# Retention, gated matrix-memory attention and expert-choice mixture over eight batches

A Trainium2 kernel in raw Bass, and a series of changes to it. Each change is traced through the code, then its result is given.

Five engine programs run in parallel, and run_pipeline gives each the same sequence of steps: step n does retention, norm and gates for batch n, attention heads for batch n - 1, and norms and routing for batch n - 2. Each Steps object lists step names in issue order, and at(name, b) turns a name and a batch into a semaphore count to wait for. x2, qT, kz, va and bfs have two slots chosen by batch parity, while PSUM is split by bank into Tb, Sb, Bb, Pb and Wb. The queue of sp loads inputs, and stores each finished x2 slot into x2_d and acc_d. After the pipeline the engines pick tokens per expert, pool gathers and scatters rows, and a last pass normalizes the result.

## The inputs

The reference program's inputs, by name, type and shape:

~~~text
x: float32 [8, 512, 512]
ctx_1024: float32 [8, 512, 512]
L0_attn_decay_logit: float32 [512]
L0_attn_W: float32 [512, 512]
L0_attn_b: float32 [512]
L0_attn_conv_w: float32 [512, 1, 5]
L0_attn_conv_b: float32 [512]
L0_xattn_igate_w: float32 [8, 1536]
L0_xattn_igate_b: float32 [8]
L0_xattn_fgate_w: float32 [8, 1536]
L0_xattn_fgate_b: float32 [8]
L0_xattn_ln_scale: float32 [512]
L0_ffn_r1_w: float32 [256, 518]
L0_ffn_r1_b: float32 [256]
L0_ffn_r2_w: float32 [32, 256]
L0_ffn_w_up: float32 [32, 2048, 512]
L0_ffn_w_down: float32 [32, 512, 1024]
L0_ffn_a_up: float32 [16, 256, 512]
L0_ffn_a_down: float32 [16, 512, 128]
~~~

## The kernel

This version passes the check below. Parts that the changes do not touch are left out, as marked.

~~~python
from contextlib import ExitStack
import concourse.bass as bass
from concourse import mybir
F32 = mybir.dt.float32
BF16 = mybir.dt.bfloat16
I32 = mybir.dt.int32
U32 = mybir.dt.uint32
ALU = mybir.AluOpType
ACT = mybir.ActivationFunctionType
AX = mybir.AxisListType
P = 128
NB, T, D = 8, 512, 512
C = D // P
TB = T // P
NT = NB * TB
TAPS, PAD = 5, 2
NH, DH = 8, 64
NE, NG = 32, 16
RH = D // 2
RM = RH // P
INTER, AINT = 1024, 128
J = INTER // P
CAP = int(1.25 * NB * T / NE)
CAP2 = CAP - P
NTOK = NB * T
NSTAT = 6
GATE = 40
VW = DH + 1
PVN = 96
LN_EPS, CELL_EPS, SPARSE, A_SCALE = 1e-5, 1e-6, 1e-6, 0.05
AFTER = [512, 896, 1152]
AFTERW = [384, 256, 128]
SCW = 1280
MAXBIT = 29
# ... lines 35 to 41 left out
    def line(self, per, k=0):
        fixed = self.off * per + k
        return fixed if isinstance(self.t, int) else self.t * per + fixed
    def landed(self, dmas=1):
        fixed = 16 * dmas * (self.off // 2 + 1)
        return fixed if isinstance(self.t, int) else self.t * (8 * dmas) + fixed
# ... lines 48 to 55 left out
    def at(self, name, b):
        per = len(self.names)
        return self.sem, b.line(per, self.lead * per + self.index[name] + 1)
# ... lines 59 to 79 left out
def run_pipeline(eng, step):
    full = dict(a=True, s=True, r=True, x1=True, x2=True)
    step(Batch(0, 0), **full | dict(s=False, r=False))
    step(Batch(0, 1), **full | dict(r=False))
    with eng.Fori(0, (NB - 4) // 2) as i:
        t = i * 2
        for p in range(2):
            step(Batch(t, 2 + p), **full)
    step(Batch(0, NB - 2), **full | dict(x2=False))
    step(Batch(0, NB - 1), **full | dict(x1=False, x2=False))
    step(Batch(0, NB), **full | dict(a=False, x1=False, x2=False))
    step(Batch(0, NB + 1), **full | dict(a=False, s=False, x1=False, x2=False))
# ... lines 92 to 100 left out
def decoder_kernel(nc, xT_d, kT_d, v_d, decay_d, WT_d, b_d, cw_d, cb_d, wi_d, wf_d, ib_d, fb_d, ln_d,
                   r1x_d, r1s_d, r1b_d, r2_d, wup_d, wdn_d, aup_d, adn_d, out_d):
    x2_d = nc.dram_tensor("x2_rows", (NTOK + CAP, D), F32, kind="Internal").ap()
    acc_d = nc.dram_tensor("acc_rows", (NTOK + CAP, D), F32, kind="Internal").ap()
    ctx = ExitStack()
    with ctx:
        def sem(name):
            return ctx.enter_context(nc.semaphore(name))
        every = {e: [] for e in ("tensor", "vector", "scalar", "pool")}
        def steps(name, names, lead=3):
            p = Steps(sem(name), names, lead)
            every[name.split("_")[-1]].append(p)
            return p
# ... lines 114 to 119 left out
        ROOM = 51520
        arena = ctx.enter_context(nc.sbuf_tensor("arena", [P, ROOM], F32))
        keep_t = ctx.enter_context(nc.sbuf_tensor("keep", [P, 1684], F32))
        bank = [ctx.enter_context(nc.psum_tensor(f"bank{i}", [P, 512], F32)) for i in range(8)]
# ... lines 124 to 141 left out
        WT = room.take(C, D)
# ... lines 143 to 157 left out
        ST = room.take(C, T)
# ... lines 159 to 164 left out
        ND = 3
# ... lines 166 to 211 left out
        Tb = bank[2]
        Sb = bank[3:5]
        Bb = bank[5]
        Pb = bank[6:8]
        ld_c = sem("ld_consts")
        ld_x = sem("ld_x")
        ld_k = sem("ld_k")
        ld_z = [sem(f"ld_kz{i}") for i in range(2)]
        ld_v = [sem(f"ld_v{i}") for i in range(2)]
        st_x2 = sem("st_x2")
        st_acc = sem("st_acc")
        st_dum = sem("st_dummy_rows")
        cs_v = steps("const_vector", ["zero", "misc", "dec1", "dec2", "gkv", "tap"], 0)
        cs_a = steps("const_scalar", ["dec"], 0)
        cs_p = steps("const_pool", ["ident0", "ident"] + [f"sel{q}" for q in range(4)] + ["iota"], 0)
        re_a = steps("ret_scalar", [x for c in range(C) for x in (f"u{c}", f"cv{c}")])
        re_v = steps("ret_vector", [x for c in range(C) for x in
                                    [f"scan{c}"] + [f"tap{k}_{c}" for k in range(TAPS - 1)]])
        re_t = steps("ret_tensor", [f"w{tb}" for tb in range(TB)])
        n1_a = steps("ln1_scalar", [f"raw{tb}" for tb in range(TB)])
        n1_v = steps("ln1_vector", [f"bn{tb}" for tb in range(TB)] + ["aggr"] + [f"out{tb}" for tb in range(TB)])
        n1_p = steps("ln1_pool", ["eps", "rstd"])
        qt_t = steps("qT_tensor", [f"t{tb}" for tb in range(TB)])
        qt_a = steps("qT_scalar", [f"q{tb}" for tb in range(TB)])
        ga_t = steps("gate_tensor", ["gates", "cols"])
        ga_a = steps("gate_scalar", ["ig", "fx", "exp", "log", "hi", "m0", "mid", "gcol", "ng", "en"])
        ga_v = steps("gate_vector", ["abs", "min", "logf", "cum", "g", "max", "neg", "r1", "lo"])
        bc_t = steps("max_tensor", [f"bc{h}" for h in range(NH)])
        at_t = steps("att_tensor", [f"s{h}_{i}" for h in range(NH) for i in range(3)])
        pv_t = steps("pv_tensor", [f"pv{h}" for h in range(NH)])
        at_a = steps("att_scalar", [x for h in range(NH) for x in (f"relu{h}", f"exp{h}")])
        at_p = steps("att_pool", [f"mask{h}" for h in range(NH)])
        at_v = steps("att_vector", [f"mul{h}_{i}" for h in range(NH) for i in range(3)])
        ev_v = steps("ev_vector", [x for h in range(NH) for x in (f"neg{h}", f"den{h}", f"eps{h}", f"rec{h}", f"out{h}")])
# ... lines 246 to 308 left out
        NSEL = MAXBIT + 1
# ... lines 310 to 331 left out
        is_p = steps("scatterindex_pool", ["copy"])
        ld_f = [sem(f"ld_fin{i}") for i in range(2)]
        st_f = [sem(f"st_fin{i}") for i in range(2)]
        fi_v = steps("fin_vector", ["bn", "aggr", "out"], 2)
        fi_p = steps("fin_pool", ["eps", "rstd"], 2)
        NCONST = 18
        block = ctx.enter_context(nc.Block())
        @block.sync
        def _(sp):
            sp.wait_ge(*cs_v.at("misc", b0))
            for dst, src in ((WT, WT_d), (wgq[:, :, 0:NH], wi_d[:, 0:C]), (wgk[:, :, 0:NH], wi_d[:, C:2 * C]),
                             (wgv[:, :, 0:NH], wi_d[:, 2 * C:]), (wgq[:, :, 32:GATE], wf_d[:, 0:C]),
                             (wgk[:, :, 32:GATE], wf_d[:, C:2 * C]), (wgv[:, :, 32:GATE], wf_d[:, 2 * C:]),
                             (gbias[0:NH], ib_d), (gbias[32:GATE], fb_d), (a_dec, decay_d), (cw, cw_d),
                             (cb, cb_d), (rb, b_d), (lns, ln_d.to_broadcast([P, D])), (r1x, r1x_d),
                             (r1s[0:NSTAT], r1s_d), (r1b, r1b_d), (r2, r2_d)):
                sp.dma_start(dst, src).then_inc(ld_c, 16)
            def load_x(b):
                sp.wait_ge(*re_v.at(f"tap{TAPS - 2}_{C - 1}", b - 1))
                sp.dma_start(xc, xT_d[b.line(1)]).then_inc(ld_x, 16)
            def load_context(b):
                sp.wait_ge(*ga_t.at("gates", b - 1))
                sp.dma_start(kT, kT_d[b.line(1)]).then_inc(ld_k, 16)
                sp.wait_ge(*pv_t.at(f"pv{NH - 1}", b - 2))
                for r in range(2):
                    half = slice(r * DH, (r + 1) * DH)
                    sp.dma_start(kz[b.slot][half, r], kT_d[b.line(1), half]).then_inc(ld_z[b.slot], 16)
                for tb in range(TB):
                    dst = va[b.slot][:, tb, 0:NH * VW].rearrange("p (h w) -> p h w", h=NH)[:, :, 0:DH]
                    sp.dma_start(dst, v_d[b.line(1), :, tb]).then_inc(ld_v[b.slot], 16)
            def store_x2(b):
                sp.wait_ge(*l2_v.at(f"out{TB - 1}", b))
                for rows, done in ((x2_d, st_x2), (acc_d, st_acc)):
                    dst = rows[0:NTOK].rearrange("(n a p) d -> n p a d", a=TB, p=P)[b.line(1)]
                    sp.dma_start(dst, x2[b.slot]).then_inc(done, 16)
            def step(n, a, s, r, x1, x2):
                if r:
                    store_x2(n - 2)
                if a:
                    load_context(n)
                if x2:
                    load_x(n + 2)
            load_x(b0)
            for rows in (x2_d, acc_d):
                sp.dma_start(rows[NTOK:NTOK + P], zeros).then_inc(st_dum, 16)
                sp.dma_start(rows[NTOK + P:], zeros[0:CAP2]).then_inc(st_dum, 16)
            load_x(b0 + 1)
            run_pipeline(sp, step)
            sp.wait_ge(*ro_v.at("save", bl))
            sp.wait_ge(*ro_t.at("lg", bl))
            sp.wait_ge(st_x2, 16 * NB)
            sp.wait_ge(st_acc, 16 * NB)
            def load_expert(e, pair):
                s = e.slot
                sp.wait_ge(*up_t.at(f"up{J - 1}", e - 2))
                sp.dma_start(wu[s], wup_d[e.line(1)]).then_inc(ld_wu[s], 16)
                sp.wait_ge(*up_t.at(f"up{J}", e - 2))
                sp.dma_start(au[s], aup_d[pair]).then_inc(ld_au[s], 16)
                sp.wait_ge(*dn_t.at("d1", e - 2))
                sp.dma_start(wd[s], wdn_d[e.line(1)]).then_inc(ld_wd[s], 16)
                sp.dma_start(ad[s], adn_d[pair]).then_inc(ld_ad[s], 16)
            for p in range(2):
# ... lines 394 to 401 left out
            def store_fin(b):
                sp.wait_ge(*fi_v.at("out", b))
                dst = out_d[b.line(1)].rearrange("(a p) d -> p a d", p=P)
                sp.dma_start(dst, fin[b.slot]).then_inc(st_f[b.slot], 16)
            sp.wait_ge(st_y, 32 * NE)
            load_fin(Batch(0, 0))
            load_fin(Batch(0, 1))
            with sp.Fori(0, (NB - 2) // 2) as i:
                t = i * 2
                for p in range(2):
                    b = Batch(t, p)
                    store_fin(b)
                    sp.wait_ge(st_f[p], b.landed())
                    load_fin(b + 2)
            for p in range(2):
# ... lines 417 to 420 left out
        def _(pe):
# ... lines 422 to 424 left out
            pe.wait_ge(*cs_v.at("gkv", b0))
            def broadcast_max(b, h):
                if h == 0:
                    pe.wait_ge(*ga_v.at("lo", b))
                    pe.wait_ge(*ga_a.at("mid", b))
                    pe.wait_ge(*at_a.at(f"exp{NH - 1}", b - 1))
                else:
                    pe.wait_ge(*at_a.at(f"exp{h - 1}", b))
                pe.matmul(Bb[:, :], sel[:, h, :], bfs[b.slot], start=True, stop=True).then_inc(bc_t(f"bc{h}"), 1)
            def retention(b, tb):
                pe.wait_ge(*re_v.at(f"tap{TAPS - 2}_{C - 1}", b))
                w = Wb[tb % 2]
                if tb < 2:
                    pe.wait_ge(*qt_a.at(f"q{tb + 2}", b - 1))
                    pe.wait_ge(*ro_a.at(f"h{tb}", b - 3))
                else:
                    pe.wait_ge(*n1_a.at(f"raw{tb - 2}", b))
                rows = slice(tb * P, (tb + 1) * P)
                for c in range(C):
                    pe.matmul(w[:, :], ST[:, c, rows], WT[:, c, :], start=(c == 0), stop=False)
                for c in range(C):
                    m = pe.matmul(w[:, c * P:(c + 1) * P], cv[:, c, rows], ident, start=False, stop=(c == C - 1))
                m.then_inc(re_t(f"w{tb}"), 1)
            def queries(b):
                for tb in range(TB):
                    w = Wb[tb % 2]
                    pe.wait_ge(*n1_v.at(f"out{tb}", b))
                    if tb >= 2:
                        pe.wait_ge(*qt_a.at(f"q{tb - 2}", b))
                    else:
                        pe.wait_ge(*ro_a.at(f"x{tb + 2}", b - 2))
                    for c in range(C):
                        m = pe.transpose(w[:, c * P:(c + 1) * P], x1[b.slot][:, tb, c * P:(c + 1) * P], ident)
                    m.then_inc(qt_t(f"t{tb}"), 1)
            def gates(b):
                pe.wait_ge(*qt_a.at(f"q{TB - 1}", b))
                pe.wait_ge(ld_k, b.line(16, 16))
                pe.wait_ge(*ga_a.at("gcol", b - 1))
                for c in range(C):
                    pe.matmul(Tb[0:GATE, :], wgq[:, c, :], qT[b.slot][:, c, :], start=(c == 0), stop=False)
                for c in range(C):
                    m = pe.matmul(Tb[0:GATE, :], wgk[:, c, :], kT[:, c, :], start=False, stop=(c == C - 1))
                m.then_inc(ga_t("gates"), 1)
            def gate_columns(b):
                pe.wait_ge(*ga_v.at("neg", b))
                pe.wait_ge(*ro_a.at("lg", b - 2))
                hold(pe)
                for tb in range(TB):
                    m = pe.transpose(Tb[:, tb * GATE:(tb + 1) * GATE], gm[0:GATE, tb * P:(tb + 1) * P],
                                     ident[0:GATE, 0:GATE])
                m.then_inc(ga_t("cols"), 1)
            def scores(b, h, chunks):
                if (h, chunks[0]) == (0, 0):
                    pe.wait_ge(ld_z[b.slot], b.landed(2))
                own = [(tb * P, P, tb, tb) for tb in range(TB)]
                rest = [(AFTER[tb] - AFTER[min(tb, 1)], AFTERW[tb], tb, tb + 1) for tb in range(TB - 1)]
                for i in chunks:
                    parts = (own, rest[:1], rest[1:])[i]
                    k = 3 * h + i
                    if k >= 2:
                        pe.wait_ge(*at_v.at(f"mul{(k - 2) // 3}_{(k - 2) % 3}", b))
                    else:
                        pe.wait_ge(*at_v.at(f"mul{NH - 1}_{1 + k}", b - 1))
                    for at, n, tb, q in parts:
                        m = pe.matmul(Sb[k % 2][:, at:at + n], kz[b.slot][:, h % 2, h // 2, tb * P:(tb + 1) * P],
                                      qT[b.slot][:, h // 2, q * P:q * P + n], start=True, stop=True)
                    m.then_inc(at_t(f"s{h}_{i}"), 1)
            def values(b, h):
                if h == 0:
                    pe.wait_ge(ld_v[b.slot], b.landed(TB))
                pe.wait_ge(*at_v.at(f"mul{h}_2", b))
                if h >= 2:
                    pe.wait_ge(*ev_v.at(f"out{h - 2}", b))
                else:
                    pe.wait_ge(*ev_v.at(f"out{NH - 2 + h}", b - 1))
                for sb in range(TB):
                    for tb in range(sb + 1):
                        at = tb * P if sb == tb else AFTER[tb] + (sb - tb - 1) * P
                        m = pe.matmul(Pb[h % 2][:, sb * PVN:(sb + 1) * PVN], Dm[h % ND][:, at:at + P],
                                      va[b.slot][:, tb, h * VW:h * VW + PVN], start=(tb == 0), stop=(tb == sb))
                m.then_inc(pv_t(f"pv{h}"), 1)
            def router_in(b, before):
                for tb in range(TB):
# ... lines 508 to 513 left out
                    else:
                        pe.wait_ge(*ro_a.at(f"h{tb}", b - 1))
                        pe.wait_ge(*qt_a.at(f"q{tb + 2}", bl))
                    for c in range(C):
                        m = pe.transpose(w[:, c * P:(c + 1) * P], x2[b.slot][:, tb, c * P:(c + 1) * P], ident)
                    m.then_inc(ro_t(f"x{tb}"), 1)
            def router_stats(b, before):
# ... lines 521 to 523 left out
                else:
                    pe.wait_ge(*ga_a.at("gcol", bl))
                    pe.wait_ge(*ro_a.at("lg", b - 1))
                for tb in range(TB):
                    m = pe.transpose(Tb[0:NSTAT, tb * P:(tb + 1) * P], st6[:, tb, :], ident)
                m.then_inc(ro_t("st"), 1)
            def router_hidden(b, k, before):
                pe.wait_ge(*ro_a.at(f"x{TB - 1}", b))
                if before:
                    pe.wait_ge(*qt_a.at(f"q{k + 2}", b + 2))
                for c in range(C):
                    pe.matmul(Wb[k][:, :], r1x[:, c, k * P:(k + 1) * P], x2T[:, c, :], start=(c == 0), stop=False)
                pe.wait_ge(*ro_a.at("st", b))
                pe.matmul(Wb[k][:, :], r1s[:, k * P:(k + 1) * P], stT, start=False, stop=True)\
                    .then_inc(ro_t(f"h{k}"), 1)
            def router_logits(b):
                pe.wait_ge(*ro_a.at("h1", b))
                for tb in range(TB):
                    for k in range(RM):
                        m = pe.matmul(Tb[:, tb * NE:(tb + 1) * NE], hg[:, k, tb * P:(tb + 1) * P], r2[:, k, :],
                                      start=(k == 0), stop=(k == RM - 1))
                m.then_inc(ro_t("lg"), 1)
            def step(n, a, s, r, x1, x2):
                if s:
                    scores(n - 1, 0, (0, 1))
                for h in range(NH):
                    if s:
                        if h + 2 < NH:
                            broadcast_max(n - 1, h + 2)
                        scores(n - 1, h, (2,))
                        if h + 1 < NH:
                            scores(n - 1, h + 1, (0, 1))
                    if a:
                        if h in (1, 2):
                            retention(n, 2 * h - 2)
                            retention(n, 2 * h - 1)
                        if h == 4:
                            queries(n)
                            gates(n)
                    if r:
                        if h == 3:
                            router_in(n - 2, a)
                        if h == 5:
                            router_stats(n - 2, a)
                        if h in (5, 6):
                            router_hidden(n - 2, h - 5, a)
                        if h == 7:
                            router_logits(n - 2)
                    if a and h == 7:
                        gate_columns(n)
                    if s:
                        values(n - 1, h)
                if a:
                    broadcast_max(n, 0)
                    broadcast_max(n, 1)
            run_pipeline(pe, step)
            pe.wait_ge(*ro_v.at("save", bl))
            for half in range(2):
                for k in range(4):
                    m = pe.transpose(Wb[half][:, k * P:(k + 1) * P], sc_all[:, half * 4 + k, :], ident)
                m.then_inc(se_t(f"scT{half}"), 1)
            pe.wait_ge(*se_p.at("iotas", b0))
            for i in range(NSEL):
                pe.wait_ge(*se_v.at(f"cmp{i}", b0))
                pe.matmul(Tb[:, 0:1], blk, cnt, start=True, stop=True).then_inc(se_t(f"cnt{i}"), 1)
            last = slice(P - 1, P)
            for name, w, after, col in (("gtc", blk, "gt", cnt), ("eqo", low, "eqscan", cmpb[:, NT // 4 - 1, last]),
                                        ("selo", low, "scan", pos[:, NT // 4 - 1, last])):
                pe.wait_ge(*se_v.at(after, b0))
                pe.matmul(Tb[:, 0:1], w, col, start=True, stop=True).then_inc(se_t(name), 1)
            pe.wait_ge(*se_v.at("masked", b0))
            for half in range(2):
# ... lines 596 to 602 left out
            def rows_in(e):
                pe.wait_ge(ld_g[e.slot], e.landed(2))
                for k in range(2):
                    pe.wait_ge(*xr_a.at(f"x{k}", e - 1))
# ... lines 607 to 664 left out
        def _(act):
# ... lines 666 to 669 left out
            def inputs(b, c):
                if c == 0:
                    act.wait_ge(ld_x, b.line(16, 16))
                    act.wait_ge(*re_t.at(f"w{TB - 1}", b - 1))
                act.activation(ST[:, c, :], xc[:, c, :], ACT.Identity, scale=a_one[:, c:c + 1])\
                    .then_inc(re_a(f"u{c}"), 1)
                act.activation(cv[:, c, :], xc[:, c, :], ACT.Identity, scale=cw[:, c, PAD:PAD + 1],
                               bias=cb[:, c:c + 1]).then_inc(re_a(f"cv{c}"), 1)
            def raw_rows(b, tb):
# ... lines 679 to 681 left out
                act.wait_ge(*re_t.at(f"w{tb}", b))
                act.activation(x1[b.slot][:, tb, :], Wb[tb % 2][:, :], ACT.Copy).then_inc(n1_a(f"raw{tb}"), 1)
            def queries(b):
                act.wait_ge(*at_t.at(f"s{NH - 1}_2", b - 2))
                for tb in range(TB):
                    act.wait_ge(*qt_t.at(f"t{tb}", b))
                    act.activation(qT[b.slot][:, :, tb * P:(tb + 1) * P],
                                   Wb[tb % 2][:, :].rearrange("p (c t) -> p c t", c=C), ACT.Copy)\
                        .then_inc(qt_a(f"q{tb}"), 1)
            def gates_1(b):
                act.wait_ge(*ga_v.at("lo", b - 1))
                act.wait_ge(*ga_t.at("gates", b))
                act.activation(g_ig[0:NH], Tb[0:NH, :], ACT.Identity, bias=gbias[0:NH]).then_inc(ga_a("ig"), 1)
                act.activation(g_fx[0:NH], Tb[32:GATE, :], ACT.Identity, bias=gbias[32:GATE]).then_inc(ga_a("fx"), 1)
            def gates_2(b):
                act.wait_ge(*ga_v.at("abs", b))
                act.activation(g_ab[0:NH], g_ab[0:NH], ACT.Exp, scale=-1.0).then_inc(ga_a("exp"), 1)
                act.wait_ge(*ga_a.at("exp", b))
                act.activation(g_l[0:NH], g_ab[0:NH], ACT.Ln, bias=1.0).then_inc(ga_a("log"), 1)
            def gates_3(b):
                act.wait_ge(*ga_v.at("max", b))
                act.wait_ge(*bc_t.at(f"bc{NH - 1}", b - 2))
                act.activation(bfs[b.slot][0:NH], g_m[0:NH], ACT.Copy, scale=-1.0).then_inc(ga_a("hi"), 1)
                act.wait_ge(*ga_v.at("r1", b))
                act.activation(g_m0[0:NH], g_r[0:NH], ACT.Copy).then_inc(ga_a("m0"), 1)
                act.activation(bfs[b.slot][32:GATE], g_r[0:NH], ACT.Copy).then_inc(ga_a("mid"), 1)
            def gates_4(b):
                act.wait_ge(*ga_t.at("cols", b))
                act.wait_ge(*ev_v.at(f"den{NH - 1}", b - 2))
                act.wait_ge(*at_a.at(f"exp{NH - 1}", b - 2))
                act.activation(gcol[b.slot], Tb[:, 0:TB * GATE].rearrange("p (a g) -> p a g", a=TB), ACT.Copy)\
                    .then_inc(ga_a("gcol"), 1)
                act.wait_ge(*ga_a.at("gcol", b))
                act.activation(ng[b.slot], gcol[b.slot][:, :, 0:NH], ACT.Copy, scale=-1.0).then_inc(ga_a("ng"), 1)
                act.activation(en[b.slot], gcol[b.slot][:, :, 32:GATE], ACT.Exp).then_inc(ga_a("en"), 1)
            def decays(b, h):
                act.wait_ge(*bc_t.at(f"bc{h}", b))
# ... lines 719 to 745 left out
            def router_2(b, k):
                act.wait_ge(*ro_t.at("lg", b - 1))
                act.wait_ge(*ro_t.at(f"h{k}", b))
                act.activation(hg[:, k, :], Wb[k][:, :], ACT.Gelu, bias=r1b[:, k:k + 1]).then_inc(ro_a(f"h{k}"), 1)
            def router_3(b):
                act.wait_ge(*ro_t.at("lg", b))
                act.wait_ge(*ro_v.at("lsub", b - 1))
                act.activation(lg, Tb[:, 0:TB * NE].rearrange("p (a e) -> p a e", a=TB), ACT.Copy)\
                    .then_inc(ro_a("lg"), 1)
            def router_4(b):
                act.wait_ge(*ro_v.at("lsub", b))
                act.activation(pr, pr, ACT.Exp).then_inc(ro_a("exp"), 1)
            def step(n, a, s, r, x1, x2):
                for h in range(NH):
                    if s and h + 2 < NH:
                        decays(n - 1, h + 2)
                    if a and h in (1, 2):
                        raw_rows(n, 2 * h - 2)
                        raw_rows(n, 2 * h - 1)
                    if r and h == 3:
                        router_1(n - 2)
                    if a and h == 4:
                        queries(n)
                        gates_1(n)
                    if r and h == 5:
                        router_stats(n - 2)
                    if a:
                        if h == 5:
                            gates_2(n)
                        if h == 6:
                            gates_3(n)
                    if r and h in (5, 6):
                        router_2(n - 2, h - 5)
                    if h >= NH - C and x1:
                        inputs(n + 1, h - (NH - C))
                    if r and h == 7:
                        router_3(n - 2)
                if r:
                    router_4(n - 2)
                if a:
                    gates_4(n)
                    decays(n, 0)
                    decays(n, 1)
            for c in range(C):
                inputs(b0, c)
            run_pipeline(act, step)
            def rows_in(e):
                act.wait_ge(*up_t.at(f"up{J}", e - 1))
                for k in range(2):
                    act.wait_ge(*xr_t.at(f"x{k}", e))
# ... lines 796 to 818 left out
        def _(dve):
# ... lines 820 to 843 left out
            def retained(b, c):
                dve.wait_ge(*re_a.at(f"u{c}", b))
                dve.tensor_tensor_scan(ST[:, c, :], a_dec[:, c:c + 1].to_broadcast([P, T]), ST[:, c, :], 0.0,
                                       ALU.mult, ALU.add).then_inc(re_v(f"scan{c}"), 1)
                dve.wait_ge(*re_a.at(f"cv{c}", b))
                for i, k in enumerate(k for k in range(TAPS) if k != PAD):
                    if i:
                        dve.wait_ge(*re_v.at(f"tap{i - 1}_{c}", b))
                    dve.scalar_tensor_tensor(cv[:, c, :], xT[:, c, k:k + T], cw[:, c, k:k + 1], cv[:, c, :],
                                             ALU.mult, ALU.add).then_inc(re_v(f"tap{i}_{c}"), 1)
            def norm1_stats(b, tb):
                if tb == 0:
                    dve.wait_ge(*n1_v.at(f"out{TB - 1}", b - 1))
                dve.wait_ge(*n1_a.at(f"raw{tb}", b))
                dve.bn_stats(bn1[:, tb, :], x1[b.slot][:, tb, :]).then_inc(n1_v(f"bn{tb}"), 1)
            def norm1(b):
                dve.wait_ge(*n1_v.at(f"bn{TB - 1}", b))
# ... lines 861 to 864 left out
            def norm1_out(b):
                dve.wait_ge(*n1_p.at("rstd", b))
                for tb in range(TB):
                    dve.tensor_scalar(x1[b.slot][:, tb, :], x1[b.slot][:, tb, :], mv1[:, tb, 0:1], rs1[:, tb:tb + 1],
                                      ALU.subtract, ALU.mult).then_inc(n1_v(f"out{tb}"), 1)
            def weigh(b, h):
                dve.wait_ge(*at_p.at(f"mask{h}", b))
                for i, (at, n) in enumerate(((0, 512), (512, 384), (896, 384))):
                    dve.wait_ge(*at_t.at(f"s{h}_{i}", b))
                    d = Dm[h % ND][:, at:at + n]
                    dve.scalar_tensor_tensor(d, Sb[(3 * h + i) % 2][:, 0:n], DH ** -0.5, d, ALU.mult, ALU.mult)\
                        .then_inc(at_v(f"mul{h}_{i}"), 1)
            def head_out(b, h):
                pv = Pb[h % 2][:, 0:TB * PVN].rearrange("p (a w) -> p a w", a=TB)
                dve.wait_ge(*pv_t.at(f"pv{h}", b))
                if h == 0:
                    dve.wait_ge(*ga_a.at("en", b))
                    dve.wait_ge(*ro_t.at(f"x{TB - 1}", b - 2))
                    dve.wait_ge(*ro_v.at("stats", b - 2))
                    if b.off >= 2:
                        dve.wait_ge(st_x2, b.line(16, -16))
                        dve.wait_ge(st_acc, b.line(16, -16))
                if h:
                    dve.wait_ge(*ev_v.at(f"out{h - 1}", b))
                else:
                    dve.wait_ge(*ev_v.at(f"out{NH - 1}", b - 1))
                dve.scalar_tensor_tensor(den, pv[:, :, DH], -1.0, en[b.slot][:, :, h], ALU.mult, ALU.max)\
                    .then_inc(ev_v(f"neg{h}"), 1)
                dve.wait_ge(*ev_v.at(f"neg{h}", b))
                dve.tensor_tensor(den, pv[:, :, DH], den, ALU.max).then_inc(ev_v(f"den{h}"), 1)
                dve.wait_ge(*ev_v.at(f"den{h}", b))
                dve.tensor_scalar(den, den, CELL_EPS, None, ALU.add).then_inc(ev_v(f"eps{h}"), 1)
                dve.wait_ge(*ev_v.at(f"eps{h}", b))
                dve.reciprocal(den, den).then_inc(ev_v(f"rec{h}"), 1)
                dve.wait_ge(*ev_v.at(f"rec{h}", b))
                dve.tensor_tensor(x2[b.slot][:, :, h * DH:(h + 1) * DH], pv[:, :, 0:DH],
                                  den.unsqueeze(2).to_broadcast([P, TB, DH]), ALU.mult).then_inc(ev_v(f"out{h}"), 1)
            def norm2_stats(b):
                dve.wait_ge(*l2_v.at(f"out{TB - 1}", b - 1))
                dve.wait_ge(*ev_v.at(f"out{NH - 1}", b))
                for tb in range(TB):
                    m = dve.bn_stats(bn2[:, tb, :], x2[b.slot][:, tb, :])
                m.then_inc(l2_v("bn2"), 1)
                dve.wait_ge(*l2_v.at("bn2", b))
                hold(dve)
                for tb in range(TB):
                    m = dve.bn_aggr(mv2[:, tb, :], bn2[:, tb, :])
                m.then_inc(l2_v("aggr2"), 1)
                dve.wait_ge(*l2_v.at("aggr2", b))
                for tb in range(TB):
                    m = dve.scalar_tensor_tensor(x2[b.slot][:, tb, :], x2[b.slot][:, tb, :], mv2[:, tb, 0:1], lns, ALU.subtract, ALU.mult)
                m.then_inc(l2_v("scaled"), 1)
            def norm3_stats(b):
                dve.wait_ge(*l2_v.at("scaled", b))
                dve.wait_ge(*l2_p.at("rstd2", b))
                for tb in range(TB):
                    m = dve.scalar_tensor_tensor(x2[b.slot][:, tb, :], x2[b.slot][:, tb, :], rs2[:, tb:tb + 1], x1[b.slot][:, tb, :],
                                                 ALU.mult, ALU.add)
                m.then_inc(l2_v("sum"), 1)
                dve.wait_ge(*l2_v.at("sum", b))
                for tb in range(TB):
                    m = dve.bn_stats(bn3[:, tb, :], x2[b.slot][:, tb, :])
                m.then_inc(l2_v("bn3"), 1)
                dve.wait_ge(*l2_v.at("bn3", b))
                hold(dve)
                for tb in range(TB):
                    m = dve.bn_aggr(mv3[:, tb, :], bn3[:, tb, :])
                m.then_inc(l2_v("aggr3"), 1)
# ... lines 933 to 937 left out
            def gates_1(b):
                dve.wait_ge(*ga_a.at("fx", b))
                dve.scalar_tensor_tensor(g_ab[0:NH], g_fx[0:NH], -1.0, g_fx[0:NH], ALU.mult, ALU.max).then_inc(ga_v("abs"), 1)
                dve.tensor_scalar(g_mn[0:NH], g_fx[0:NH], 0.0, None, ALU.min).then_inc(ga_v("min"), 1)
            def gates_2(b):
                dve.wait_ge(*ga_a.at("log", b))
                dve.wait_ge(*ga_v.at("min", b))
                dve.tensor_tensor(g_lf[0:NH], g_mn[0:NH], g_l[0:NH], ALU.subtract).then_inc(ga_v("logf"), 1)
                dve.wait_ge(*ga_v.at("logf", b))
                dve.tensor_tensor_scan(g_cs[0:NH], ones[0:NH].to_broadcast([NH, T]), g_lf[0:NH], 0.0,
                                       ALU.mult, ALU.add).then_inc(ga_v("cum"), 1)
                dve.wait_ge(*ga_v.at("cum", b))
                dve.wait_ge(*ga_t.at("cols", b - 1))
                dve.tensor_tensor(gm[0:NH], g_ig[0:NH], g_cs[0:NH], ALU.subtract).then_inc(ga_v("g"), 1)
                dve.wait_ge(*ga_v.at("g", b))
                dve.tensor_tensor_scan(g_m[0:NH], gm[0:NH], gm[0:NH], -3.0e38, ALU.max, ALU.max).then_inc(ga_v("max"), 1)
                dve.wait_ge(*ga_v.at("max", b))
                dve.scalar_tensor_tensor(gm[32:GATE], g_cs[0:NH], -1.0, g_m[0:NH], ALU.mult, ALU.subtract)\
                    .then_inc(ga_v("neg"), 1)
            def gates_3(b):
                dve.wait_ge(*ga_a.at("hi", b))
                dve.scalar_tensor_tensor(g_r[0:NH], g_m[0:NH], -1.0, bfs[b.slot][0:NH], ALU.mult, ALU.subtract)\
                    .then_inc(ga_v("r1"), 1)
            def gates_4(b):
                dve.wait_ge(*ga_a.at("m0", b))
                dve.tensor_tensor(bfs[b.slot][64:64 + NH], g_r[0:NH], g_m0[0:NH], ALU.subtract).then_inc(ga_v("lo"), 1)
# ... lines 964 to 1039 left out
                dve.wait_ge(*ro_v.at("oh", b))
                dve.tensor_tensor(oh0, oh0, oh1, ALU.add).then_inc(ro_v("ohs"), 1)
                dve.wait_ge(*ro_v.at("ohs", b))
                pair = (b - b.slot).line(NE // 2)
                dve.tensor_tensor(sc_all[:, b.slot * TB:(b.slot + 1) * TB, bass.ds(pair, NE)], oh0, pr, ALU.mult)\
                    .then_inc(ro_v("save"), 1)
            def tiles_of(ap, b):
                return ap.rearrange("p (n a) e -> p n a e", a=TB)[:, b.line(1)]
            def step(n, a, s, r, x1, x2):
                for h in range(NH):
                    if s:
                        weigh(n - 1, h)
                        if h:
                            head_out(n - 1, h - 1)
                    if r:
                        if h == 0:
                            norm2_stats(n - 2)
                        if h == 1:
                            norm3_stats(n - 2)
                        if h == 2:
                            norm3_out(n - 2)
                            router_stats(n - 2, 0)
                    if a and h in (2, 3):
                        norm1_stats(n, 2 * h - 4)
                        norm1_stats(n, 2 * h - 3)
                    if a and h == 3:
                        norm1(n)
                    if r and h == 3:
                        router_stats(n - 2, 1)
                    if a and h == 3:
                        norm1_out(n)
                    if r and h == 4:
                        router_stats(n - 2, 2)
                        router_stats(n - 2, 3)
                    if a:
                        if h == 5:
                            gates_1(n)
                        if h == 6:
                            gates_2(n)
                        if h == 7:
                            gates_3(n)
                    if h > NH - C and x1:
                        retained(n + 1, h - (NH - C) - 1)
                    if a and h == 7:
                        gates_4(n)
                if r:
                    softmax_1(n - 2)
                if s:
                    head_out(n - 1, NH - 1)
                if x1:
                    retained(n + 1, C - 1)
                if r:
                    softmax_2(n - 2)
                    top_two(n - 2)
            for c in range(C):
                retained(b0, c)
            run_pipeline(dve, step)
            dve.wait_ge(*ro_v.at("save", bl))
            dve.wait_ge(*se_p.at("iotas", b0))
            for half in range(2):
# ... lines 1100 to 1106 left out
            for i in range(NSEL):
                dve.tensor_scalar(cmpb, scT, thf, None, ALU.is_ge, ALU.add, accum_out=cnt).then_inc(se_v(f"cmp{i}"), 1)
                dve.wait_ge(*se_t.at(f"cnt{i}", b0))
                dve.tensor_scalar(bit, Tb[:, 0:1], float(CAP), None, ALU.is_ge).then_inc(se_v(f"bit{i}"), 1)
                dve.wait_ge(*se_v.at(f"bit{i}", b0))
                dve.scalar_tensor_tensor(lo, bit, MAXBIT - i, lo, ALU.logical_shift_left, ALU.bitwise_or)\
# ... lines 1113 to 1118 left out
            dve.wait_ge(*se_t.at("gtc", b0))
            dve.tensor_scalar(need, Tb[:, 0:1], -1.0, float(CAP), ALU.mult, ALU.add).then_inc(se_v("need"), 1)
            dve.tensor_scalar(off, thf, 0.0, 2.0, ALU.is_equal, ALU.mult).then_inc(se_v("off"), 1)
            dve.wait_ge(*se_v.at("off", b0))
            dve.tensor_tensor(off, off, thf, ALU.add).then_inc(se_v("eqthr"), 1)
            dve.wait_ge(*se_v.at("eqthr", b0))
            dve.tensor_scalar(eq, scT, off, None, ALU.is_equal).then_inc(se_v("eq"), 1)
# ... lines 1126 to 1228 left out
        def _(pool):
# ... lines 1230 to 1243 left out
            def power(var, rs, eps, done_eps, wait_eps, done):
                hold(pool)
                pool.tensor_scalar(rs, var, eps, None, ALU.add).then_inc(done_eps, 1)
                pool.wait_ge(*wait_eps)
                pool.tensor_tensor(rs, rs, negh, ALU.pow).then_inc(done, 1)
            def mask(b, h):
                pool.wait_ge(*at_a.at(f"exp{h}", b))
# ... lines 1251 to 1254 left out
                m.then_inc(at_p(f"mask{h}"), 1)
            def step(n, a, s, r, x1, x2):
                for h in range(NH):
                    if r and h == 0:
                        pool.wait_ge(*l2_v.at("aggr2", n - 2))
                        power(mv2[:, :, 1], rs2, LN_EPS, l2_p("eps2"), l2_p.at("eps2", n - 2), l2_p("rstd2"))
                    if r and h == 1:
                        pool.wait_ge(*l2_v.at("aggr3", n - 2))
                        power(mv3[:, :, 1], rs3, LN_EPS, l2_p("eps3"), l2_p.at("eps3", n - 2), l2_p("rstd3"))
                    if a and h == 3:
                        pool.wait_ge(*n1_v.at("aggr", n))
                        power(mv1[:, :, 1], rs1, LN_EPS, n1_p("eps"), n1_p.at("eps", n), n1_p("rstd"))
                    if r and h == 3:
                        pool.wait_ge(*ro_v.at("vars", n - 2))
                        pool.tensor_tensor(vr[:, 0, :], vr[:, 0, :], posh, ALU.pow).then_inc(ro_p("std"), 1)
                        pool.tensor_tensor(vr[:, 1, :], vr[:, 1, :], posh, ALU.pow).then_inc(ro_p("l2"), 1)
                    if s and h + 2 < NH:
                        mask(n - 1, h + 2)
                if a:
                    mask(n, 0)
                    mask(n, 1)
            run_pipeline(pool, step)
            pool.wait_ge(*ro_v.at("save", bl))
            pool.wait_ge(*ro_t.at("lg", bl))
            pool.wait_ge(st_x2, 16 * NB)
            pool.wait_ge(st_acc, 16 * NB)
            pool.memset(blk, 0.0)
            pool.memset(low, 0.0).then_inc(se_p("blk0"), 1)
            for i, d in enumerate((0, -1, 1, -2, 2, -3, 3)):
                pool.wait_ge(*se_p.at(f"blk{i}", b0))
                if d < 0:
                    select(low, [[-1, P]], -32 * d, 1, ALU.not_equal, 1.0, se_p(f"low{-d}"))
                select(blk, [[-1, P]], -32 * d, 1, ALU.not_equal, 1.0, se_p(f"blk{i + 1}"))
            pool.iota(iota_l, pattern=[[1, P]], base=1, channel_multiplier=0, allow_small_or_imprecise_dtypes=True)
            pool.iota(iota_h, pattern=[[1, 2 * NE]], base=0, channel_multiplier=0, allow_small_or_imprecise_dtypes=True)
            pool.iota(tid, pattern=[[P, NT]], base=1, channel_multiplier=1, allow_small_or_imprecise_dtypes=True)
            pool.iota(iota_s.rearrange("p (e k) -> p e k", k=2), pattern=[[0, NE], [P, 2]], base=NTOK + 1,
                      channel_multiplier=1, allow_small_or_imprecise_dtypes=True).then_inc(se_p("iotas"), 1)
            def columns(e, ix, done):
                pool.tensor_copy(ix[e.slot], idx_l.rearrange("p (e k) -> p e k", k=2)[:, e.line(1)]).then_inc(done, 1)
            def gather(e):
                pool.wait_ge(*xr_t.at("x1", e - 2))
                columns(e, idx_g, ig_p("copy"))
                pool.wait_ge(*ig_p.at("copy", e))
# ... lines 1299 to 1303 left out
            def scatter(e):
                if e.off:
                    pool.wait_ge(st_y, e.line(32))
                columns(e, idx_s, is_p("copy"))
                pool.wait_ge(*is_p.at("copy", e))
# ... lines 1309 to 1335 left out
def kernel(**inputs):
# ... lines 1337 to 1370 left out
    for name, a in arrays.items():
        a = np.ascontiguousarray(a)
        feed[f"in_{name}"] = a
        args.append(nc.dram_tensor(f"in_{name}", a.shape, mybir.dt.from_np(a.dtype), kind="ExternalInput").ap())
    out = nc.dram_tensor("out", (NB, T, D), F32, kind="ExternalOutput")
# ... lines 1376 to 1379 left out
~~~

## The check

Each version is built for the chip and then run in the instruction-level simulator with its race detector on. The run must end, and the outputs must be finite and agree with the reference within bounds. A version can fail by a data race (a PSUM bank conflict among them), a semaphore race, a deadlock, NaN or inf, wrong values, a read of memory that it has not written, or a refusal by the build. The simulator fills memory that was never written with NaN and refuses most reads of bytes that still belong to an earlier tile.

## Change 1, to the kernel above

This one passes the check and is taken as given; some later changes start from it.

~~~diff
--- before.py
+++ after.py
@@ -218,8 +218,8 @@
         ld_k = sem("ld_k")
         ld_z = [sem(f"ld_kz{i}") for i in range(2)]
         ld_v = [sem(f"ld_v{i}") for i in range(2)]
-        st_x2 = sem("st_x2")
-        st_acc = sem("st_acc")
+        st_x2 = [sem(f"st_x2_{i}") for i in range(2)]
+        st_acc = [sem(f"st_acc{i}") for i in range(2)]
         st_dum = sem("st_dummy_rows")
         cs_v = steps("const_vector", ["zero", "misc", "dec1", "dec2", "gkv", "tap"], 0)
         cs_a = steps("const_scalar", ["dec"], 0)
@@ -338,6 +338,8 @@
         block = ctx.enter_context(nc.Block())
         @block.sync
         def _(sp):
+            for done in st_x2 + st_acc:
+                sp.sem_inc(done, 16)
             sp.wait_ge(*cs_v.at("misc", b0))
             for dst, src in ((WT, WT_d), (wgq[:, :, 0:NH], wi_d[:, 0:C]), (wgk[:, :, 0:NH], wi_d[:, C:2 * C]),
                              (wgv[:, :, 0:NH], wi_d[:, 2 * C:]), (wgq[:, :, 32:GATE], wf_d[:, 0:C]),
@@ -363,12 +365,12 @@
                 sp.wait_ge(*l2_v.at(f"out{TB - 1}", b))
                 for rows, done in ((x2_d, st_x2), (acc_d, st_acc)):
                     dst = rows[0:NTOK].rearrange("(n a p) d -> n p a d", a=TB, p=P)[b.line(1)]
-                    sp.dma_start(dst, x2[b.slot]).then_inc(done, 16)
+                    sp.dma_start(dst, x2[b.slot]).then_inc(done[b.slot], 16)
             def step(n, a, s, r, x1, x2):
+                if a:
+                    load_context(n)
                 if r:
                     store_x2(n - 2)
-                if a:
-                    load_context(n)
                 if x2:
                     load_x(n + 2)
             load_x(b0)
@@ -379,8 +381,8 @@
             run_pipeline(sp, step)
             sp.wait_ge(*ro_v.at("save", bl))
             sp.wait_ge(*ro_t.at("lg", bl))
-            sp.wait_ge(st_x2, 16 * NB)
-            sp.wait_ge(st_acc, 16 * NB)
+            for done in st_x2 + st_acc:
+                sp.wait_ge(done, 16 * NB // 2)
             def load_expert(e, pair):
                 s = e.slot
                 sp.wait_ge(*up_t.at(f"up{J - 1}", e - 2))
@@ -881,9 +883,8 @@
                     dve.wait_ge(*ga_a.at("en", b))
                     dve.wait_ge(*ro_t.at(f"x{TB - 1}", b - 2))
                     dve.wait_ge(*ro_v.at("stats", b - 2))
-                    if b.off >= 2:
-                        dve.wait_ge(st_x2, b.line(16, -16))
-                        dve.wait_ge(st_acc, b.line(16, -16))
+                    dve.wait_ge(st_x2[b.slot], b.landed())
+                    dve.wait_ge(st_acc[b.slot], b.landed())
                 if h:
                     dve.wait_ge(*ev_v.at(f"out{h - 1}", b))
                 else:
@@ -1276,8 +1277,8 @@
             run_pipeline(pool, step)
             pool.wait_ge(*ro_v.at("save", bl))
             pool.wait_ge(*ro_t.at("lg", bl))
-            pool.wait_ge(st_x2, 16 * NB)
-            pool.wait_ge(st_acc, 16 * NB)
+            for done in st_x2 + st_acc:
+                pool.wait_ge(done, 16 * NB // 2 + 16)
             pool.memset(blk, 0.0)
             pool.memset(low, 0.0).then_inc(se_p("blk0"), 1)
             for i, d in enumerate((0, -1, 1, -2, 2, -3, 3)):
~~~

## Change 2, on top of change 1

~~~diff
--- before.py
+++ after.py
@@ -382,7 +382,7 @@
             sp.wait_ge(*ro_v.at("save", bl))
             sp.wait_ge(*ro_t.at("lg", bl))
             for done in st_x2 + st_acc:
-                sp.wait_ge(done, 16 * NB // 2)
+                sp.wait_ge(done, 16 * NB // 2 + 16)
             def load_expert(e, pair):
                 s = e.slot
                 sp.wait_ge(*up_t.at(f"up{J - 1}", e - 2))
@@ -573,10 +573,10 @@
                             router_logits(n - 2)
                     if a and h == 7:
                         gate_columns(n)
+                        broadcast_max(n, 0)
                     if s:
                         values(n - 1, h)
                 if a:
-                    broadcast_max(n, 0)
                     broadcast_max(n, 1)
             run_pipeline(pe, step)
             pe.wait_ge(*ro_v.at("save", bl))
@@ -704,10 +704,11 @@
                 act.wait_ge(*ga_v.at("max", b))
                 act.wait_ge(*bc_t.at(f"bc{NH - 1}", b - 2))
                 act.activation(bfs[b.slot][0:NH], g_m[0:NH], ACT.Copy, scale=-1.0).then_inc(ga_a("hi"), 1)
+            def gates_4(b):
                 act.wait_ge(*ga_v.at("r1", b))
                 act.activation(g_m0[0:NH], g_r[0:NH], ACT.Copy).then_inc(ga_a("m0"), 1)
                 act.activation(bfs[b.slot][32:GATE], g_r[0:NH], ACT.Copy).then_inc(ga_a("mid"), 1)
-            def gates_4(b):
+            def gates_5(b):
                 act.wait_ge(*ga_t.at("cols", b))
                 act.wait_ge(*ev_v.at(f"den{NH - 1}", b - 2))
                 act.wait_ge(*at_a.at(f"exp{NH - 1}", b - 2))
@@ -780,12 +781,15 @@
                         router_2(n - 2, h - 5)
                     if h >= NH - C and x1:
                         inputs(n + 1, h - (NH - C))
+                    if a and h == 6:
+                        gates_4(n)
                     if r and h == 7:
                         router_3(n - 2)
+                if a:
+                    gates_5(n)
                 if r:
                     router_4(n - 2)
                 if a:
-                    gates_4(n)
                     decays(n, 0)
                     decays(n, 1)
             for c in range(C):
@@ -1047,14 +1051,14 @@
             def tiles_of(ap, b):
                 return ap.rearrange("p (n a) e -> p n a e", a=TB)[:, b.line(1)]
             def step(n, a, s, r, x1, x2):
+                if r:
+                    norm2_stats(n - 2)
                 for h in range(NH):
                     if s:
                         weigh(n - 1, h)
                         if h:
                             head_out(n - 1, h - 1)
                     if r:
-                        if h == 0:
-                            norm2_stats(n - 2)
                         if h == 1:
                             norm3_stats(n - 2)
                         if h == 2:
@@ -1077,10 +1081,10 @@
                             gates_1(n)
                         if h == 6:
                             gates_2(n)
-                        if h == 7:
-                            gates_3(n)
                     if h > NH - C and x1:
                         retained(n + 1, h - (NH - C) - 1)
+                    if a and h == 6:
+                        gates_3(n)
                     if a and h == 7:
                         gates_4(n)
                 if r:
~~~

The change raises sp's final store wait, issues broadcast_max(n, 0) right after gate_columns, splits the scalar gate work into gates_4 and gates_5, and moves norm2_stats and the vector gates_3 earlier. Two things are to be checked: whether lo and mid can arrive without needing values(n - 1, NH - 1), and whether the ga_a and ga_v steps are still issued in their listed order.

broadcast_max(n, 0) waits for lo and mid of batch n and for exp7 of batch n - 1. mid is issued by the scalar gates_4 at h == 6 after r1, and r1 by the vector gates_3 at h == 6 after hi. lo is issued by the vector gates_4 at h == 7. Ahead of it on that queue stand weigh(n - 1, 7) and head_out(n - 1, 6). They need scores(n - 1, 7, (2,)), which PE issues at the top of h == 7, and pv6, which it issues at h == 6. head_out(n - 1, NH - 1), the vector code that waits for pv7, stands after the loop, and exp7 comes from decays at h == 5. Nothing awaited lies behind values(n - 1, 7).

The scalar order is ig, fx; exp, log; hi; m0, mid; gcol, ng, en. The vector order is abs, min; logf, cum, g, max, neg; r1; lo. Both match the lists, so every at() count keeps its meaning. norm2_stats waits only for vector steps of the previous step and for its own bn2 and aggr2, and sp's target is 16 + 4 * 16 = 80, which is reached.

Verdict: it passes the check.

Result: the version passed the check.

## Change 3, on top of change 1

~~~diff
--- before.py
+++ after.py
@@ -382,7 +382,7 @@
             sp.wait_ge(*ro_v.at("save", bl))
             sp.wait_ge(*ro_t.at("lg", bl))
             for done in st_x2 + st_acc:
-                sp.wait_ge(done, 16 * NB // 2)
+                sp.wait_ge(done, 16 * NB // 2 + 16)
             def load_expert(e, pair):
                 s = e.slot
                 sp.wait_ge(*up_t.at(f"up{J - 1}", e - 2))
@@ -1278,7 +1278,7 @@
             pool.wait_ge(*ro_v.at("save", bl))
             pool.wait_ge(*ro_t.at("lg", bl))
             for done in st_x2 + st_acc:
-                pool.wait_ge(done, 16 * NB // 2 + 16)
+                pool.wait_ge(done, 16 * NB // 2)
             pool.memset(blk, 0.0)
             pool.memset(low, 0.0).then_inc(se_p("blk0"), 1)
             for i, d in enumerate((0, -1, 1, -2, 2, -3, 3)):
~~~

The change raises sp's final wait on the st_x2 and st_acc semaphores by 16 and lowers pool's wait on them by 16. Two things are to be checked: whether each semaphore reaches sp's new target of 16 * NB // 2 + 16, and whether pool's wait ensures that the last stores from x2 into x2_d and acc_d have landed before pool's later work touches those bytes.

Each semaphore gets 16 from `sp.sem_inc(done, 16)` and 16 from each store of its slot. NB // 2 = 4 batches use a slot, so it ends at 80. The target on sp is 16 * 8 // 2 + 16 = 80, and all the stores are issued before that wait, so it is met.

Pool now waits for 64. The store of batch 6 follows `l2_v.at(f"out{TB - 1}", b)`, so it follows head_out(6, 0), which waited for st_x2[0] to reach landed() = 64. That 64 is the start plus batches 0, 2 and 4; the store of batch 6 into rows 3072 to 3583 of x2_d makes it 80. Pool's other waits, save and lg, count vector and tensor work, and sp's own wait stands on another queue.

Pool's gather then fetches rows of x2_d. The Trainium skill (DMA: Bandwidth & Descriptors) leaves only a completion semaphore to order one DMA after another, so this read races with that store.

Verdict: it fails with a data race.

Result: the version failed with a data race.

~~~text
RaceCondition: Single-core race (core 0)
READ(x2_rows) without proper synchronization with prior op WRITE(x2_rows) that updates st_x2_0 to 80, but this READ only waited on st_x2_0 >= 64. Both are SDMA packets (numbered per (queue, engine) ring, over the whole run, in the order their producers registered them): prior is packets on HWDGE queue of SP (qSPDynamicHW) engines 0,1,2,3,4,5,6,7,8,9,10,11,12,13,14,15 (#98 on engine 0); current is packet #0 on SWDGE queue 0 (qPoolDynamic) engine 15: different DMA queues, and nothing but a waited semaphore orders packets across queues. Remedy: wait the earlier DMA's semaphore before issuing the  [cut]
[cut]
~~~

## Change 4, on top of change 1

~~~diff
--- before.py
+++ after.py
@@ -338,8 +338,6 @@
         block = ctx.enter_context(nc.Block())
         @block.sync
         def _(sp):
-            for done in st_x2 + st_acc:
-                sp.sem_inc(done, 16)
             sp.wait_ge(*cs_v.at("misc", b0))
             for dst, src in ((WT, WT_d), (wgq[:, :, 0:NH], wi_d[:, 0:C]), (wgk[:, :, 0:NH], wi_d[:, C:2 * C]),
                              (wgv[:, :, 0:NH], wi_d[:, 2 * C:]), (wgq[:, :, 32:GATE], wf_d[:, 0:C]),
@@ -382,7 +380,7 @@
             sp.wait_ge(*ro_v.at("save", bl))
             sp.wait_ge(*ro_t.at("lg", bl))
             for done in st_x2 + st_acc:
-                sp.wait_ge(done, 16 * NB // 2)
+                sp.wait_ge(done, 16 * NB // 2 + 16)
             def load_expert(e, pair):
                 s = e.slot
                 sp.wait_ge(*up_t.at(f"up{J - 1}", e - 2))
~~~

The change removes the starting increments of 16 on the st_x2 and st_acc semaphores and raises sp's final wait on them to 16 * NB // 2 + 16. Two things are to be checked: whether head_out's wait for b.landed() can be met for the first batch in each slot, and whether NB // 2 stores per slot bring each semaphore to the final targets on sp and pool.

For batch 0, b.landed() is 16 * (0 // 2 + 1) = 16. The vector queue meets head_out(0, 0) in step 1 at h == 1, and there waits for st_x2[0] to be 16. The semaphore is 0, and what adds to it is store_x2, first for batch 0 in sp's step 2.

In step 1, sp stands at load_x(3), which waits for `re_v.at(f"tap{TAPS - 2}_{C - 1}", b - 1)`, the last tap of batch 2. That tap is issued by retained(2, 3), after the loop of the vector step 1 and so behind head_out(0, 0). The store would be blocked as well: it waits for out3 of l2_v for batch 0, and the norm of that batch starts behind a wait for out7 of head_out. The vector queue waits for sp, and sp waits for the vector queue.

At the end, four stores of 16 give 64, while sp and pool both ask for 80. This second fault stands after run_pipeline, so step 1 stops everything first.

Verdict: it deadlocks.

Result: the version deadlocked.

~~~text
DeadlockException: Deadlock detected!
simulate(): machine quiescent with 35 timeline(s) still parked — deadlock:
  Core 0: DVE waits for SP, SP waits for DVE.
  The program has branches, so an instruction said to be still to come may never run.
  Core 0: DVE is stuck at I-5550 (EventSemaphore, just before kernel.py:890): st_x2_0 (Sem108) is 0 and must be >= 16. SP I-156 (DMACopy, kernel.py:366) would add 16, but com
~~~

## Change 5, on top of change 2

~~~diff
--- before.py
+++ after.py
@@ -233,7 +233,7 @@
         n1_p = steps("ln1_pool", ["eps", "rstd"])
         qt_t = steps("qT_tensor", [f"t{tb}" for tb in range(TB)])
         qt_a = steps("qT_scalar", [f"q{tb}" for tb in range(TB)])
-        ga_t = steps("gate_tensor", ["gates", "cols"])
+        ga_t = steps("gate_tensor", ["gates_k", "gates", "cols"])
         ga_a = steps("gate_scalar", ["ig", "fx", "exp", "log", "hi", "m0", "mid", "gcol", "ng", "en"])
         ga_v = steps("gate_vector", ["abs", "min", "logf", "cum", "g", "max", "neg", "r1", "lo"])
         bc_t = steps("max_tensor", [f"bc{h}" for h in range(NH)])
@@ -338,8 +338,6 @@
         block = ctx.enter_context(nc.Block())
         @block.sync
         def _(sp):
-            for done in st_x2 + st_acc:
-                sp.sem_inc(done, 16)
             sp.wait_ge(*cs_v.at("misc", b0))
             for dst, src in ((WT, WT_d), (wgq[:, :, 0:NH], wi_d[:, 0:C]), (wgk[:, :, 0:NH], wi_d[:, C:2 * C]),
                              (wgv[:, :, 0:NH], wi_d[:, 2 * C:]), (wgq[:, :, 32:GATE], wf_d[:, 0:C]),
@@ -458,14 +456,17 @@
                     for c in range(C):
                         m = pe.transpose(w[:, c * P:(c + 1) * P], x1[b.slot][:, tb, c * P:(c + 1) * P], ident)
                     m.then_inc(qt_t(f"t{tb}"), 1)
-            def gates(b):
-                pe.wait_ge(*qt_a.at(f"q{TB - 1}", b))
+            def gates_k(b):
                 pe.wait_ge(ld_k, b.line(16, 16))
                 pe.wait_ge(*ga_a.at("gcol", b - 1))
+                pe.wait_ge(*ro_a.at("lg", b - 3))
                 for c in range(C):
-                    pe.matmul(Tb[0:GATE, :], wgq[:, c, :], qT[b.slot][:, c, :], start=(c == 0), stop=False)
+                    m = pe.matmul(Tb[0:GATE, :], wgk[:, c, :], kT[:, c, :], start=(c == 0), stop=False)
+                m.then_inc(ga_t("gates_k"), 1)
+            def gates_q(b):
+                pe.wait_ge(*qt_a.at(f"q{TB - 1}", b))
                 for c in range(C):
-                    m = pe.matmul(Tb[0:GATE, :], wgk[:, c, :], kT[:, c, :], start=False, stop=(c == C - 1))
+                    m = pe.matmul(Tb[0:GATE, :], wgq[:, c, :], qT[b.slot][:, c, :], start=False, stop=(c == C - 1))
                 m.then_inc(ga_t("gates"), 1)
             def gate_columns(b):
                 pe.wait_ge(*ga_v.at("neg", b))
@@ -546,22 +547,26 @@
                                       start=(k == 0), stop=(k == RM - 1))
                 m.then_inc(ro_t("lg"), 1)
             def step(n, a, s, r, x1, x2):
-                if s:
-                    scores(n - 1, 0, (0, 1))
                 for h in range(NH):
                     if s:
                         if h + 2 < NH:
                             broadcast_max(n - 1, h + 2)
-                        scores(n - 1, h, (2,))
+                        if h:
+                            scores(n - 1, h, (2,))
                         if h + 1 < NH:
                             scores(n - 1, h + 1, (0, 1))
                     if a:
-                        if h in (1, 2):
-                            retention(n, 2 * h - 2)
-                            retention(n, 2 * h - 1)
+                        if h == 0:
+                            retention(n, 0)
+                            retention(n, 1)
+                        if h == 1:
+                            gates_k(n)
+                        if h == 2:
+                            retention(n, 2)
+                            retention(n, 3)
                         if h == 4:
                             queries(n)
-                            gates(n)
+                            gates_q(n)
                     if r:
                         if h == 3:
                             router_in(n - 2, a)
@@ -577,7 +582,9 @@
                     if s:
                         values(n - 1, h)
                 if a:
+                    scores(n, 0, (0, 1))
                     broadcast_max(n, 1)
+                    scores(n, 0, (2,))
             run_pipeline(pe, step)
             pe.wait_ge(*ro_v.at("save", bl))
             for half in range(2):
@@ -779,8 +786,8 @@
                             gates_3(n)
                     if r and h in (5, 6):
                         router_2(n - 2, h - 5)
-                    if h >= NH - C and x1:
-                        inputs(n + 1, h - (NH - C))
+                    if NH - C - 1 <= h < NH - 1 and x1:
+                        inputs(n + 1, h - (NH - C - 1))
                     if a and h == 6:
                         gates_4(n)
                     if r and h == 7:
@@ -1051,14 +1058,13 @@
             def tiles_of(ap, b):
                 return ap.rearrange("p (n a) e -> p n a e", a=TB)[:, b.line(1)]
             def step(n, a, s, r, x1, x2):
-                if r:
-                    norm2_stats(n - 2)
                 for h in range(NH):
-                    if s:
+                    if s and h:
                         weigh(n - 1, h)
-                        if h:
-                            head_out(n - 1, h - 1)
+                        head_out(n - 1, h - 1)
                     if r:
+                        if h == 0:
+                            norm2_stats(n - 2)
                         if h == 1:
                             norm3_stats(n - 2)
                         if h == 2:
@@ -1081,18 +1087,23 @@
                             gates_1(n)
                         if h == 6:
                             gates_2(n)
-                    if h > NH - C and x1:
-                        retained(n + 1, h - (NH - C) - 1)
+                    if h == 5 and x1:
+                        retained(n + 1, 0)
+                        retained(n + 1, 1)
+                    if h == 6 and x1:
+                        retained(n + 1, 2)
                     if a and h == 6:
                         gates_3(n)
                     if a and h == 7:
                         gates_4(n)
+                    if h == 7 and x1:
+                        retained(n + 1, 3)
+                if s:
+                    head_out(n - 1, NH - 1)
                 if r:
                     softmax_1(n - 2)
-                if s:
-                    head_out(n - 1, NH - 1)
-                if x1:
-                    retained(n + 1, C - 1)
+                if a:
+                    weigh(n, 0)
                 if r:
                     softmax_2(n - 2)
                     top_two(n - 2)
~~~

The change removes the starting increments on st_x2 and st_acc, splits gates into gates_k and gates_q, and moves retention, inputs, retained and head 0's scores and weigh earlier. Two things are to be checked: whether Tb keeps the gates_k partial sums untouched until gates_q adds to them, and whether head_out's waits for b.landed() can be met for the first batch in each slot.

gates_k opens Tb[0:GATE] at h == 1 with start=(c == 0), after gcol of b - 1 and lg of b - 3, the scalar reads that end the previous step's use of Tb. gates_q adds at h == 4 with start=False. The other writers of Tb, router_stats at h == 5 and router_logits and gate_columns at h == 7, come later, and scores, values and broadcast_max use Sb, Pb and Bb. The partial sums stay.

head_out(0, 0) runs in the vector step 1 at h == 1 and waits for st_x2[0] to reach landed() = 16. With no starting 16 it is 0, and the first store from slot 0 is store_x2(0), in sp's step 2. In its step 1, sp is held in load_x(3), which waits for the last tap of batch 2. retained(2, 3) issues that tap at h == 7 of the vector step 1, behind head_out(0, 0). Each queue waits for the other.

The final targets of 80 against 4 * 16 = 64 are a second fault, but they stand after run_pipeline.

Verdict: it deadlocks.

Result: the version deadlocked.

~~~text
DeadlockException: Deadlock detected!
simulate(): machine quiescent with 35 timeline(s) still parked — deadlock:
  Core 0: DVE waits for SP, SP waits for DVE.
  The program has branches, so an instruction said to be still to come may never run.
  Core 0: DVE is stuck at I-5554 (EventSemaphore, just before kernel.py:903): st_x2_0 (Sem108) is 0 and must be >= 16. SP I-156 (DMACopy, kernel.py:366) would add 16, but com
~~~

## Change 6, on top of change 2

~~~diff
--- before.py
+++ after.py
@@ -233,7 +233,7 @@
         n1_p = steps("ln1_pool", ["eps", "rstd"])
         qt_t = steps("qT_tensor", [f"t{tb}" for tb in range(TB)])
         qt_a = steps("qT_scalar", [f"q{tb}" for tb in range(TB)])
-        ga_t = steps("gate_tensor", ["gates", "cols"])
+        ga_t = steps("gate_tensor", ["gates_k", "gates", "cols"])
         ga_a = steps("gate_scalar", ["ig", "fx", "exp", "log", "hi", "m0", "mid", "gcol", "ng", "en"])
         ga_v = steps("gate_vector", ["abs", "min", "logf", "cum", "g", "max", "neg", "r1", "lo"])
         bc_t = steps("max_tensor", [f"bc{h}" for h in range(NH)])
@@ -352,7 +352,7 @@
                 sp.wait_ge(*re_v.at(f"tap{TAPS - 2}_{C - 1}", b - 1))
                 sp.dma_start(xc, xT_d[b.line(1)]).then_inc(ld_x, 16)
             def load_context(b):
-                sp.wait_ge(*ga_t.at("gates", b - 1))
+                sp.wait_ge(*ga_t.at("gates_k", b - 1))
                 sp.dma_start(kT, kT_d[b.line(1)]).then_inc(ld_k, 16)
                 sp.wait_ge(*pv_t.at(f"pv{NH - 1}", b - 2))
                 for r in range(2):
@@ -458,14 +458,17 @@
                     for c in range(C):
                         m = pe.transpose(w[:, c * P:(c + 1) * P], x1[b.slot][:, tb, c * P:(c + 1) * P], ident)
                     m.then_inc(qt_t(f"t{tb}"), 1)
-            def gates(b):
-                pe.wait_ge(*qt_a.at(f"q{TB - 1}", b))
+            def gates_k(b):
                 pe.wait_ge(ld_k, b.line(16, 16))
                 pe.wait_ge(*ga_a.at("gcol", b - 1))
+                pe.wait_ge(*ro_a.at("lg", b - 3))
                 for c in range(C):
-                    pe.matmul(Tb[0:GATE, :], wgq[:, c, :], qT[b.slot][:, c, :], start=(c == 0), stop=False)
+                    m = pe.matmul(Tb[0:GATE, :], wgk[:, c, :], kT[:, c, :], start=(c == 0), stop=False)
+                m.then_inc(ga_t("gates_k"), 1)
+            def gates_q(b):
+                pe.wait_ge(*qt_a.at(f"q{TB - 1}", b))
                 for c in range(C):
-                    m = pe.matmul(Tb[0:GATE, :], wgk[:, c, :], kT[:, c, :], start=False, stop=(c == C - 1))
+                    m = pe.matmul(Tb[0:GATE, :], wgq[:, c, :], qT[b.slot][:, c, :], start=False, stop=(c == C - 1))
                 m.then_inc(ga_t("gates"), 1)
             def gate_columns(b):
                 pe.wait_ge(*ga_v.at("neg", b))
@@ -546,22 +549,26 @@
                                       start=(k == 0), stop=(k == RM - 1))
                 m.then_inc(ro_t("lg"), 1)
             def step(n, a, s, r, x1, x2):
-                if s:
-                    scores(n - 1, 0, (0, 1))
                 for h in range(NH):
                     if s:
                         if h + 2 < NH:
                             broadcast_max(n - 1, h + 2)
-                        scores(n - 1, h, (2,))
+                        if h:
+                            scores(n - 1, h, (2,))
                         if h + 1 < NH:
                             scores(n - 1, h + 1, (0, 1))
                     if a:
-                        if h in (1, 2):
-                            retention(n, 2 * h - 2)
-                            retention(n, 2 * h - 1)
+                        if h == 0:
+                            retention(n, 0)
+                            retention(n, 1)
+                        if h == 1:
+                            gates_k(n)
+                        if h == 2:
+                            retention(n, 2)
+                            retention(n, 3)
                         if h == 4:
                             queries(n)
-                            gates(n)
+                            gates_q(n)
                     if r:
                         if h == 3:
                             router_in(n - 2, a)
@@ -577,7 +584,9 @@
                     if s:
                         values(n - 1, h)
                 if a:
+                    scores(n, 0, (0, 1))
                     broadcast_max(n, 1)
+                    scores(n, 0, (2,))
             run_pipeline(pe, step)
             pe.wait_ge(*ro_v.at("save", bl))
             for half in range(2):
@@ -779,8 +788,8 @@
                             gates_3(n)
                     if r and h in (5, 6):
                         router_2(n - 2, h - 5)
-                    if h >= NH - C and x1:
-                        inputs(n + 1, h - (NH - C))
+                    if NH - C - 1 <= h < NH - 1 and x1:
+                        inputs(n + 1, h - (NH - C - 1))
                     if a and h == 6:
                         gates_4(n)
                     if r and h == 7:
@@ -1051,14 +1060,13 @@
             def tiles_of(ap, b):
                 return ap.rearrange("p (n a) e -> p n a e", a=TB)[:, b.line(1)]
             def step(n, a, s, r, x1, x2):
-                if r:
-                    norm2_stats(n - 2)
                 for h in range(NH):
-                    if s:
+                    if s and h:
                         weigh(n - 1, h)
-                        if h:
-                            head_out(n - 1, h - 1)
+                        head_out(n - 1, h - 1)
                     if r:
+                        if h == 0:
+                            norm2_stats(n - 2)
                         if h == 1:
                             norm3_stats(n - 2)
                         if h == 2:
@@ -1081,18 +1089,23 @@
                             gates_1(n)
                         if h == 6:
                             gates_2(n)
-                    if h > NH - C and x1:
-                        retained(n + 1, h - (NH - C) - 1)
+                    if h == 5 and x1:
+                        retained(n + 1, 0)
+                        retained(n + 1, 1)
+                    if h == 6 and x1:
+                        retained(n + 1, 2)
                     if a and h == 6:
                         gates_3(n)
                     if a and h == 7:
                         gates_4(n)
+                    if h == 7 and x1:
+                        retained(n + 1, 3)
+                if s:
+                    head_out(n - 1, NH - 1)
                 if r:
                     softmax_1(n - 2)
-                if s:
-                    head_out(n - 1, NH - 1)
-                if x1:
-                    retained(n + 1, C - 1)
+                if a:
+                    weigh(n, 0)
                 if r:
                     softmax_2(n - 2)
                     top_two(n - 2)
~~~

The change splits gates into gates_k and gates_q, lets load_context wait on gates_k, and moves retention, inputs, retained and head 0's scores and weigh earlier. Two things are to be checked: whether Tb keeps the gates_k partial sums untouched until gates_q adds to them, and whether scores(n, 0, (2,)) and weigh(n, 0) at the end of a step wait only on work that can already proceed.

gates_k starts Tb at h == 1 after gcol of b - 1 and lg of b - 3 have read it; gates_q adds with start=False at h == 4. router_stats, router_logits and gate_columns write Tb from h == 5 on. The Trainium skill (PSUM — Partial Sum Buffer) says a starting matmul clears status bits only in its own bank, so starts in Sb, Pb, Bb and Wb leave the sums alone. In the printed lines kT is read by gates_k only, so load_context may follow it.

At the end of a step, scores(n, 0, (0, 1)) waits for mul7_1 and mul7_2 of n - 1, issued by weigh(n - 1, 7) at h == 7. broadcast_max(n, 1) waits for exp0, and decays(n, 0) already has bc0 from h == 7. router_4 ahead of it needs the lsub of softmax_1, which precedes weigh(n, 0). weigh(n, 0) has mask0 after exp0 and has s0_0, so it issues mul0_0. That frees Sb[0] for scores(n, 0, (2,)), whose s0_2 serves weigh's third part. Each wait points to work already queued ahead.

Verdict: it passes the check.

Result: the version passed the check.
